# Pairwise bilinear embedding interactions followed by a three-layer MLP tower

A Trainium2 kernel in raw Bass, and a series of changes to it. Each change is traced through the code, then its result is given.

The kernel gathers `N` embeddings per row, forms one bilinear product per field pair, and feeds the pair sums and the dense columns in `z` to three dense layers. The pairs are cut into units of at most eight, walked from step `KS - 1` down to 0 with two fields per step. The tensor engine transposes a step's embeddings into `tpsum`, the scalar engine copies them to `xT`, and the tensor engine multiplies them with the parameter rows in `slab` into one of three `upsum` tiles. The vector engine multiplies each `upsum` tile with the partner embeddings into `prod_v` or `prod_s`, and the vector or scalar engine sums each product into `z`. Counting semaphores such as `slab_in`, `x_ready`, `u_ready`, `multiplied` and `reduced_s` order every hand-over and every reuse of a slot.

## The inputs

The reference program's inputs, by name, type and shape:

~~~text
dense_ctx: float32 [512, 16]
ids: int32 [512, 40]
tbl_0: float32 [1250, 64]
tbl_1: float32 [12500, 64]
tbl_2: float32 [12500, 64]
tbl_3: float32 [1250, 64]
tbl_4: float32 [125000, 64]
tbl_5: float32 [12500, 64]
tbl_6: float32 [12500, 64]
tbl_7: float32 [125000, 64]
tbl_8: float32 [1250, 64]
tbl_9: float32 [1000, 64]
tbl_10: float32 [1250, 64]
tbl_11: float32 [1000, 64]
tbl_12: float32 [1250, 64]
tbl_13: float32 [1250, 64]
tbl_14: float32 [1250, 64]
tbl_15: float32 [12500, 64]
tbl_16: float32 [12500, 64]
tbl_17: float32 [1250, 64]
tbl_18: float32 [1250, 64]
tbl_19: float32 [1250, 64]
tbl_20: float32 [1000, 64]
tbl_21: float32 [1000, 64]
tbl_22: float32 [1250, 64]
tbl_23: float32 [1250, 64]
tbl_24: float32 [12500, 64]
tbl_25: float32 [1000, 64]
tbl_26: float32 [125000, 64]
tbl_27: float32 [1250, 64]
tbl_28: float32 [1000, 64]
tbl_29: float32 [1250, 64]
tbl_30: float32 [1250, 64]
tbl_31: float32 [1250, 64]
tbl_32: float32 [1250, 64]
tbl_33: float32 [1000, 64]
tbl_34: float32 [1250, 64]
tbl_35: float32 [1250, 64]
tbl_36: float32 [1000, 64]
tbl_37: float32 [1000, 64]
tbl_38: float32 [1000, 64]
tbl_39: float32 [1000, 64]
W_top1: float32 [796, 512]
b_top1: float32 [512]
W_top2: float32 [512, 256]
b_top2: float32 [256]
W_top3: float32 [256, 1]
L0_rec_param: float32 [64, 780, 64]
~~~

## The kernel

This version passes the check below.

~~~python
import concourse.bass as bass
from concourse import mybir
from contextlib import ExitStack
F32 = mybir.dt.float32
U32 = mybir.dt.uint32
ALU = mybir.AluOpType
ACT = mybir.ActivationFunctionType
AX_X = mybir.AxisListType.X
P = 128
U_TILES = 3
SLABS = 3
X_SLOTS = 2
D_SLOTS = 2
A_SLOTS = 4
PAIRS = 8
def plan_units(N, E):
    def first_pair(i):
        return i * (N - 1) - i * (i - 1) // 2
    units = []
    busy = {"vector": 0.0, "scalar": 0.0}
    for k in range(N // 2 - 1, -1, -1):
        for i in (2 * k + 1, 2 * k):
            for j0 in range(i + 1, N, PAIRS):
                n = min(PAIRS, N - j0)
                for half in range(2):
                    busy["vector"] += 70 + 1.04 * 2 * n * E
                    cost = {"vector": 70 + 1.04 * 2 * n * E, "scalar": 2 * n * 220.0}
                    by = min(busy, key=lambda e: busy[e] + cost[e])
                    busy[by] += cost[by]
                    units.append({"k": k, "i": i, "j0": j0, "n": n, "half": half, "by": by,
                                  "pair": first_pair(i) + j0 - i - 1})
    return units
def pairwise_tower_kernel(nc, dense_ctx, ids, tables, param, W_top1, b_top1, W_top2, b_top2, W_top3, out):
    B, N = ids.shape
    E = tables[0].shape[1]
    BB = B // P
    NP = N * (N - 1) // 2
    DC = dense_ctx.shape[1]
    Z = NP + DC
    H1, H2 = W_top2.shape
    G = -(-Z // P)
    M1, M2 = H1 // P, H2 // P
    BANK = 512
    KS = N // 2
    LAST = G - 1
    assert BB == 4 and 2 * E == P and PAIRS * E == BANK and N % 2 == 0
    units = plan_units(N, E)
    NU = len(units)
    steps = [[u for u in range(NU) if units[u]["k"] == k] for k in range(KS)]
    def done_by(engine, u):
        return sum(1 for x in units[:u + 1] if x["by"] == engine)
    def group_units(g):
        lo, hi = g * P, min((g + 1) * P, NP)
        return max(u for u in range(NU) if units[u]["pair"] < hi and units[u]["pair"] + units[u]["n"] > lo)
    with ExitStack() as ctx:
        def sb(name, shape, dt=F32):
            return ctx.enter_context(nc.sbuf_tensor(name, shape, dt))
        def ps(name, shape):
            return ctx.enter_context(nc.psum_tensor(name, shape, F32))
        def sem(name):
            return ctx.enter_context(nc.semaphore(name))
        rows_id = sb("rows_id", [P, BB, N], ids.dtype)
        emb = sb("emb", [P, BB, N, E])
        xT = sb("xT", [P, X_SLOTS, B])
        slab = sb("slab", [P, SLABS, (N - 1) * E])
        prod_v = sb("prod_v", [P, D_SLOTS, 2 * BANK])
        prod_s = sb("prod_s", [P, A_SLOTS, 2 * BANK])
        z = sb("z", [P, BB, Z])
        zT = sb("zT", [P, G, B])
        w1 = sb("w1", [P, G, H1])
        w2 = sb("w2", [P, M1, H2])
        w3 = sb("w3", [P, M2])
        b1 = sb("b1", [P, M1])
        b2 = sb("b2", [P, M2])
        part = sb("part", [P, M1, B])
        h1 = sb("h1", [P, M1, B])
        h2 = sb("h2", [P, M2, B])
        yT = sb("yT", [1, B])
        ident = sb("ident", [P, P])
        upsum = [ps(f"upsum{t}", [P, 2, BANK]) for t in range(U_TILES)]
        tpsum = ps("tpsum", [P, B])
        mpsum = ps("mpsum", [P, B])
        ids_in = sem("ids_in")
        weights_in = sem("weights_in")
        dense_in = sem("dense_in")
        gathered = [sem(f"gathered{k}") for k in range(KS)]
        slab_in = [sem(f"slab_in{s}") for s in range(SLABS)]
        ident_zero = sem("ident_zero")
        ident_ready = sem("ident_ready")
        x_turned = sem("x_turned")
        x_ready = sem("x_ready")
        u_ready = sem("u_ready")
        multiplied = sem("multiplied")
        reduced_v = sem("reduced_v")
        reduced_s = sem("reduced_s")
        m_ready = sem("m_ready")
        m_taken = sem("m_taken")
        h1_ready = sem("h1_ready")
        sum_ready = sem("sum_ready")
        l1_done = sem("l1_done")
        l2_done = sem("l2_done")
        h2_ready = sem("h2_ready")
        y_done = sem("y_done")
        y_ready = sem("y_ready")
        stored = sem("stored")
        def step_before(k):
            return sum(len(steps[x]) for x in range(k + 1, KS))
        def group_rows(g):
            return min(P, Z - g * P)
        def slot(u):
            by = units[u]["by"]
            n = done_by(by, u) - 1
            ring = prod_v if by == "vector" else prod_s
            cols = 2 * units[u]["n"] * E
            return ring[:, n % (D_SLOTS if by == "vector" else A_SLOTS), 0:cols], n
        WEIGHTS = 16 * 6
        block = ctx.enter_context(nc.Block())
        @block.sync
        def _(sp):
            sp.dma_start(rows_id[:], ids.rearrange("(c p) f -> p c f", p=P)).then_inc(ids_in, 16)
            def load_slab(k):
                s = k % SLABS
                if k + SLABS < KS:
                    sp.wait_ge(u_ready, step_before(k + SLABS) + len(steps[k + SLABS]))
                for i in (2 * k, 2 * k + 1):
                    n = N - 1 - i
                    lo = (i % 2) * E
                    first = i * (N - 1) - i * (i - 1) // 2
                    if n:
                        sp.dma_start(slab[lo:lo + E, s, 0:n * E],
                                     param[:, first:first + n, :].rearrange("e q f -> e (q f)")).then_inc(slab_in[s], 16)
            for k in range(KS - 1, KS - 1 - SLABS, -1):
                load_slab(k)
            sp.dma_start(z[:, :, NP:Z], dense_ctx.rearrange("(c p) d -> p c d", p=P)).then_inc(dense_in, 16)
            sp.dma_start(w1[:, 0:LAST, :], W_top1[0:LAST * P, :].rearrange("(g p) n -> p g n", p=P)).then_inc(weights_in, 16)
            sp.dma_start(w1[0:group_rows(LAST), LAST, :], W_top1[LAST * P:Z, :]).then_inc(weights_in, 16)
            sp.dma_start(w2[:], W_top2.rearrange("(m p) n -> p m n", p=P)).then_inc(weights_in, 16)
            sp.dma_start(w3[:], W_top3).then_inc(weights_in, 16)
            sp.dma_start(b1[:], b_top1).then_inc(weights_in, 16)
            sp.dma_start(b2[:], b_top2).then_inc(weights_in, 16)
            for k in range(KS - 1 - SLABS, -1, -1):
                load_slab(k)
            sp.wait_ge(y_ready, 1)
            sp.dma_start(out.rearrange("b o -> o b"), yT[:]).then_inc(stored, 16)
            sp.wait_ge(stored, 16)
        @block.gpsimd
        def _(pool):
            pool.memset(ident[:], 0.0).then_inc(ident_zero, 1)
            pool.wait_ge(ident_zero, 1)
            pool.affine_select(out=ident[:], in_=ident[:], compare_op=ALU.not_equal, fill=1.0, base=0,
                               pattern=[[-1, P]], channel_multiplier=1).then_inc(ident_ready, 1)
            pool.wait_ge(ids_in, 16)
            for k in range(KS - 1, -1, -1):
                for f in (2 * k + 1, 2 * k):
                    for c in range(BB):
                        pool.indirect_dma_start(
                            emb[:, c, f, :], None, tables[f],
                            bass.IndirectOffsetOnAxis(ap=rows_id[:, c, f:f + 1].bitcast(U32), axis=0),
                        ).then_inc(gathered[k], 16)
        @block.tensor
        def _(pe):
            pe.wait_ge(ident_ready, 1)
            mm_count = [0]
            def turn_step(k):
                pe.wait_ge(gathered[k], 16 * 2 * BB)
                if k < KS - 1:
                    pe.wait_ge(x_ready, KS - 1 - k)
                for c in range(BB):
                    last = pe.transpose(tpsum[:, c * P:(c + 1) * P],
                                        emb[:, c, 2 * k:2 * k + 2, :].rearrange("p f e -> p (f e)"), ident[:])
                last.then_inc(x_turned, 1)
            def take_m():
                if mm_count[0]:
                    pe.wait_ge(m_taken, mm_count[0])
                mm_count[0] += 1
            def turn_group(g):
                u = group_units(g)
                if g == LAST:
                    pe.wait_ge(dense_in, 16)
                pe.wait_ge(reduced_v, done_by("vector", u))
                pe.wait_ge(reduced_s, done_by("scalar", u))
                take_m()
                for c in range(BB):
                    last = pe.transpose(mpsum[0:group_rows(g), c * P:(c + 1) * P],
                                        z[:, c, g * P:g * P + group_rows(g)], ident[:])
                last.then_inc(m_ready, 1)
            def layer1_part(m):
                if m == 0:
                    pe.wait_ge(weights_in, WEIGHTS)
                take_m()
                for g in range(LAST, 0, -1):
                    rows = group_rows(g)
                    last = pe.matmul(mpsum[:], w1[0:rows, g, m * P:(m + 1) * P], zT[0:rows, g, :],
                                     start=(g == LAST), stop=(g == 1))
                last.then_inc(m_ready, 1)
            after = {}
            for g in range(LAST, 0, -1):
                after.setdefault(min(group_units(g) + 8, NU - 1), []).append((turn_group, g))
            at = group_units(1) + 12
            for m in range(M1):
                after.setdefault(min(at + 3 * m, NU - 1), []).append((layer1_part, m))
            turn_step(KS - 1)
            for k in range(KS - 1, -1, -1):
                mine = steps[k]
                s, x = k % SLABS, k % X_SLOTS
                dmas = 1 if k == KS - 1 else 2
                before = sum(1 if q == KS - 1 else 2 for q in range(k + SLABS, KS, SLABS))
                pe.wait_ge(slab_in[s], 16 * (before + dmas))
                pe.wait_ge(x_ready, KS - k)
                turn_at = mine[max(0, len(mine) - 4)]
                for u in mine:
                    if u == turn_at and k > 0:
                        turn_step(k - 1)
                    d = units[u]
                    if u >= U_TILES:
                        pe.wait_ge(multiplied, u - U_TILES + 1)
                    lo = (d["i"] % 2) * E
                    c0 = (d["j0"] - d["i"] - 1) * E
                    for q in range(2):
                        c = 2 * d["half"] + q
                        last = pe.matmul(upsum[u % U_TILES][:, q, 0:d["n"] * E],
                                         xT[lo:lo + E, x, c * P:(c + 1) * P],
                                         slab[lo:lo + E, s, c0:c0 + d["n"] * E], start=True, stop=True)
                    last.then_inc(u_ready, 1)
                    for fn, arg in after.get(u, []):
                        fn(arg)
            turn_group(0)
            pe.wait_ge(m_taken, mm_count[0])
            pe.wait_ge(multiplied, NU)
            for m in range(M1):
                pe.matmul(upsum[m // 2][:, m % 2, :], w1[:, 0, m * P:(m + 1) * P], zT[:, 0, :],
                          start=True, stop=True).then_inc(l1_done, 1)
            for m in range(M1):
                pe.wait_ge(h1_ready, m + 1)
                for n in range(M2):
                    last = pe.matmul(upsum[2][:, n, :], w2[:, m, n * P:(n + 1) * P], h1[:, m, :],
                                     start=(m == 0), stop=(m == M1 - 1))
                    if m == M1 - 1:
                        last.then_inc(l2_done, 1)
            for n in range(M2):
                pe.wait_ge(h2_ready, n + 1)
                last = pe.matmul(mpsum[0:1, :], w3[:, n:n + 1], h2[:, n, :], start=(n == 0), stop=(n == M2 - 1))
            last.then_inc(y_done, 1)
        @block.vector
        def _(dve):
            pending = []
            def reduce(u):
                d = units[u]
                ring, n = slot(u)
                dve.wait_ge(multiplied, u + 1)
                c = 2 * d["half"]
                dve.tensor_reduce(z[:, c:c + 2, d["pair"]:d["pair"] + d["n"]],
                                  ring.rearrange("p (c q f) -> p c q f", c=2, f=E), AX_X, ALU.add).then_inc(reduced_v, 1)
            for u in range(NU):
                d = units[u]
                if u == 0 or units[u - 1]["k"] != d["k"]:
                    dve.wait_ge(gathered[d["k"]], 16 * 2 * BB)
                ring, n = slot(u)
                if d["by"] == "vector":
                    if n >= D_SLOTS:
                        dve.wait_ge(reduced_v, n - D_SLOTS + 1)
                elif n >= A_SLOTS:
                    dve.wait_ge(reduced_s, n - A_SLOTS + 1)
                dve.wait_ge(u_ready, u + 1)
                c = 2 * d["half"]
                w = d["n"] * E
                dve.tensor_tensor(ring.rearrange("p (c w) -> p c w", c=2), upsum[u % U_TILES][:, :, 0:w],
                                  emb[:, c:c + 2, d["j0"]:d["j0"] + d["n"], :].rearrange("p c j f -> p c (j f)"),
                                  ALU.mult).then_inc(multiplied, 1)
                if pending:
                    reduce(pending.pop(0))
                if d["by"] == "vector":
                    pending.append(u)
            for u in pending:
                reduce(u)
            for m in range(M1):
                dve.wait_ge(l1_done, m + 1)
                dve.wait_ge(m_taken, LAST + M1)
                dve.tensor_tensor(h1[:, m, :], upsum[m // 2][:, m % 2, :], part[:, m, :], ALU.add).then_inc(sum_ready, 1)
        @block.scalar
        def _(act):
            taken = [0]
            def copy_x(k):
                act.wait_ge(x_turned, KS - k)
                if k + X_SLOTS < KS:
                    act.wait_ge(u_ready, step_before(k + X_SLOTS) + len(steps[k + X_SLOTS]))
                act.activation(xT[:, k % X_SLOTS, :], tpsum[:], ACT.Copy).then_inc(x_ready, 1)
            def copy_group(g):
                taken[0] += 1
                act.wait_ge(m_ready, taken[0])
                rows = group_rows(g)
                act.activation(zT[0:rows, g, :], mpsum[0:rows, :], ACT.Copy).then_inc(m_taken, 1)
            def copy_part(m):
                taken[0] += 1
                act.wait_ge(m_ready, taken[0])
                if m == 0:
                    act.wait_ge(weights_in, WEIGHTS)
                act.activation(part[:, m, :], mpsum[:], ACT.Identity, bias=b1[:, m:m + 1]).then_inc(m_taken, 1)
            def reduce(u):
                d = units[u]
                ring, n = slot(u)
                act.wait_ge(multiplied, u + 1)
                for r in range(2):
                    for q in range(d["n"]):
                        at = (r * d["n"] + q) * E
                        last = act.activation(ring[:, at:at + E], ring[:, at:at + E], ACT.Copy,
                                              accum_out=z[:, 2 * d["half"] + r, d["pair"] + q:d["pair"] + q + 1])
                last.then_inc(reduced_s, 1)
            after = {}
            for g in range(LAST, 0, -1):
                after.setdefault(min(group_units(g) + 8, NU - 1), []).append((copy_group, g))
            at = group_units(1) + 12
            for m in range(M1):
                after.setdefault(min(at + 3 * m, NU - 1), []).append((copy_part, m))
            copy_x(KS - 1)
            late = []
            for k in range(KS - 1, -1, -1):
                mine = steps[k]
                turn_at = mine[max(0, len(mine) - 4)]
                for u in mine:
                    if u == turn_at and k > 0:
                        copy_x(k - 1)
                    for fn, arg in after.get(u, []):
                        late.append((fn, arg))
                    if units[u]["by"] == "scalar":
                        reduce(u)
                    while late:
                        fn, arg = late.pop(0)
                        fn(arg)
            copy_group(0)
            for m in range(M1):
                act.wait_ge(sum_ready, m + 1)
                act.activation(h1[:, m, :], h1[:, m, :], ACT.Relu).then_inc(h1_ready, 1)
            for n in range(M2):
                act.wait_ge(l2_done, n + 1)
                act.activation(h2[:, n, :], upsum[2][:, n, :], ACT.Relu, bias=b2[:, n:n + 1]).then_inc(h2_ready, 1)
            act.wait_ge(y_done, 1)
            act.activation(yT[:], mpsum[0:1, :], ACT.Copy).then_inc(y_ready, 1)
def kernel(**inputs):
    import numpy as np
    import concourse.bacc as bacc
    from concourse.bass_utils import run_bass_kernel_spmd
    nc = bacc.Bacc("TRN2", target_bir_lowering=False, num_devices=1)
    arrays = {}
    def give(name, a):
        a = np.ascontiguousarray(a)
        arrays[name] = a
        return nc.dram_tensor(name, a.shape, mybir.dt.from_np(a.dtype), kind="ExternalInput").ap()
    named = {n: give(n, inputs[n]) for n in ("dense_ctx", "ids", "W_top1", "W_top2")}
    for n in ("b_top1", "b_top2", "W_top3"):
        named[n] = give(n, np.asarray(inputs[n]).reshape(-1, P).T)
    n_fields = inputs["ids"].shape[1]
    tables = [give(f"tbl_{f}", inputs[f"tbl_{f}"]) for f in range(n_fields)]
    param = give("param", np.asarray(inputs["L0_rec_param"]).transpose(2, 1, 0))
    out = nc.dram_tensor("out", (inputs["ids"].shape[0], 1), F32, kind="ExternalOutput").ap()
    pairwise_tower_kernel(nc, tables=tables, param=param, out=out, **named)
    r = run_bass_kernel_spmd(nc, [arrays], core_ids=[0])
    return r.results[0]["out"]
~~~

## The check

Each version is built for the chip and then run in the instruction-level simulator with its race detector on. The run must end, and the outputs must be finite and agree with the reference within bounds. A version can fail by a data race (a PSUM bank conflict among them), a semaphore race, a deadlock, NaN or inf, wrong values, a read of memory that it has not written, or a refusal by the build. The simulator fills memory that was never written with NaN and refuses most reads of bytes that still belong to an earlier tile.

## Change 1, to the kernel above

~~~diff
--- before.py
+++ after.py
@@ -65,6 +65,7 @@
         slab = sb("slab", [P, SLABS, (N - 1) * E])
         prod_v = sb("prod_v", [P, D_SLOTS, 2 * BANK])
         prod_s = sb("prod_s", [P, A_SLOTS, 2 * BANK])
+        junk = sb("junk", [P, 2, E])
         z = sb("z", [P, BB, Z])
         zT = sb("zT", [P, G, B])
         w1 = sb("w1", [P, G, H1])
@@ -135,9 +136,9 @@
             sp.dma_start(w1[:, 0:LAST, :], W_top1[0:LAST * P, :].rearrange("(g p) n -> p g n", p=P)).then_inc(weights_in, 16)
             sp.dma_start(w1[0:group_rows(LAST), LAST, :], W_top1[LAST * P:Z, :]).then_inc(weights_in, 16)
             sp.dma_start(w2[:], W_top2.rearrange("(m p) n -> p m n", p=P)).then_inc(weights_in, 16)
-            sp.dma_start(w3[:], W_top3).then_inc(weights_in, 16)
-            sp.dma_start(b1[:], b_top1).then_inc(weights_in, 16)
-            sp.dma_start(b2[:], b_top2).then_inc(weights_in, 16)
+            sp.dma_start(w3[:], W_top3.rearrange("(m p) o -> p (m o)", p=P)).then_inc(weights_in, 16)
+            sp.dma_start(b1[:], b_top1.rearrange("(m p) -> p m", p=P)).then_inc(weights_in, 16)
+            sp.dma_start(b2[:], b_top2.rearrange("(m p) -> p m", p=P)).then_inc(weights_in, 16)
             for k in range(KS - 1 - SLABS, -1, -1):
                 load_slab(k)
             sp.wait_ge(y_ready, 1)
@@ -280,6 +281,7 @@
         @block.scalar
         def _(act):
             taken = [0]
+            junked = [0]
             def copy_x(k):
                 act.wait_ge(x_turned, KS - k)
                 if k + X_SLOTS < KS:
@@ -300,10 +302,12 @@
                 d = units[u]
                 ring, n = slot(u)
                 act.wait_ge(multiplied, u + 1)
+                if n:
+                    act.wait_ge(reduced_s, n)
                 for r in range(2):
                     for q in range(d["n"]):
                         at = (r * d["n"] + q) * E
-                        last = act.activation(ring[:, at:at + E], ring[:, at:at + E], ACT.Copy,
+                        last = act.activation(junk[:, r, :], ring[:, at:at + E], ACT.Copy,
                                               accum_out=z[:, 2 * d["half"] + r, d["pair"] + q:d["pair"] + q + 1])
                 last.then_inc(reduced_s, 1)
             after = {}
@@ -346,9 +350,7 @@
         a = np.ascontiguousarray(a)
         arrays[name] = a
         return nc.dram_tensor(name, a.shape, mybir.dt.from_np(a.dtype), kind="ExternalInput").ap()
-    named = {n: give(n, inputs[n]) for n in ("dense_ctx", "ids", "W_top1", "W_top2")}
-    for n in ("b_top1", "b_top2", "W_top3"):
-        named[n] = give(n, np.asarray(inputs[n]).reshape(-1, P).T)
+    named = {n: give(n, inputs[n]) for n in ("dense_ctx", "ids", "W_top1", "b_top1", "W_top2", "b_top2", "W_top3")}
     n_fields = inputs["ids"].shape[1]
     tables = [give(f"tbl_{f}", inputs[f"tbl_{f}"]) for f in range(n_fields)]
     param = give("param", np.asarray(inputs["L0_rec_param"]).transpose(2, 1, 0))
~~~

The change sends the scalar engine's reduction copies to a new buffer `junk`, adds a wait on `reduced_s`, and loads `W_top3`, `b_top1` and `b_top2` through rearranged views instead of host transposes. Two things are to be checked: whether the build accepts the rearranged loads of `w3`, `b1` and `b2`, and whether all writes to the same `junk[:, r, :]` are ordered.

`W_top3.rearrange("(m p) o -> p (m o)", p=P)` gives each partition elements that lie `P` = 128 apart, so the last dimension has step 128. The two bias views `"(m p) -> p m"` have the same step. The diff also removes the host's `.T`, which together with `np.ascontiguousarray` in `give` had made each partition's data one contiguous run. The Trainium skill's page "DMA: Bandwidth & Descriptors" states that a strided last dimension lowers to one descriptor per element. In this kernel the build takes such a load only with an explicit permission, and neither the `dma_start` lines nor a surrounding context gives one. The `w3` line is the first of the three in the sync block, so the build stops there.

In `reduce`, `act.wait_ge(reduced_s, n)` stands once, before the loops, and orders a unit after the previous scalar unit. Inside a unit, `d["n"]` activations write the same `junk[:, r, :]` with no wait between them. That is a second fault, but it shows only when the program executes, and a refused program never does.

Verdict: the build refuses it.

Result: the version was refused by the build.

~~~text
ValueError: Your last dimension for W_top3 ap.ap=[[1, 128], [128, 2]] isn't contiguous! This results in O(n) DMAs for 1 element each. Fix or silence with `dma_start(..., allow_slow_non_contiguous=True)` or `with nc.allow_non_contiguous_dma(reason=...)`, which add [1, 1] padding
  line 358, in kernel: pairwise_tower_kernel(nc, tables=tables, param=param, out=out, **named)
  line 119, in pairwise_tower_kernel: @block.sync
  line 139, in _: sp.dma_start(w3[:], W_top3.rearrange("(m p) o -> p (m o)", p=P)).then_inc(weights_in, 16)
~~~

## Change 2, to the kernel above

~~~diff
--- before.py
+++ after.py
@@ -61,7 +61,7 @@
             return ctx.enter_context(nc.semaphore(name))
         rows_id = sb("rows_id", [P, BB, N], ids.dtype)
         emb = sb("emb", [P, BB, N, E])
-        xT = sb("xT", [P, X_SLOTS, B])
+        xT = sb("xT", [P, X_SLOTS, 2, B])
         slab = sb("slab", [P, SLABS, (N - 1) * E])
         prod_v = sb("prod_v", [P, D_SLOTS, 2 * BANK])
         prod_s = sb("prod_s", [P, A_SLOTS, 2 * BANK])
@@ -86,6 +86,7 @@
         gathered = [sem(f"gathered{k}") for k in range(KS)]
         slab_in = [sem(f"slab_in{s}") for s in range(SLABS)]
         ident_zero = sem("ident_zero")
+        x_zeroed = sem("x_zeroed")
         ident_ready = sem("ident_ready")
         x_turned = sem("x_turned")
         x_ready = sem("x_ready")
@@ -122,13 +123,12 @@
                 s = k % SLABS
                 if k + SLABS < KS:
                     sp.wait_ge(u_ready, step_before(k + SLABS) + len(steps[k + SLABS]))
+                n = N - 1 - 2 * k
                 for i in (2 * k, 2 * k + 1):
-                    n = N - 1 - i
                     lo = (i % 2) * E
-                    first = i * (N - 1) - i * (i - 1) // 2
-                    if n:
-                        sp.dma_start(slab[lo:lo + E, s, 0:n * E],
-                                     param[:, first:first + n, :].rearrange("e q f -> e (q f)")).then_inc(slab_in[s], 16)
+                    first = i * (N - 1) - i * (i - 1) // 2 - i % 2
+                    sp.dma_start(slab[lo:lo + E, s, 0:n * E],
+                                 param[:, first:first + n, :].rearrange("e q f -> e (q f)")).then_inc(slab_in[s], 16)
             for k in range(KS - 1, KS - 1 - SLABS, -1):
                 load_slab(k)
             sp.dma_start(z[:, :, NP:Z], dense_ctx.rearrange("(c p) d -> p c d", p=P)).then_inc(dense_in, 16)
@@ -160,6 +160,7 @@
         @block.tensor
         def _(pe):
             pe.wait_ge(ident_ready, 1)
+            pe.wait_ge(x_zeroed, 1)
             mm_count = [0]
             def turn_step(k):
                 pe.wait_ge(gathered[k], 16 * 2 * BB)
@@ -214,13 +215,12 @@
                     d = units[u]
                     if u >= U_TILES:
                         pe.wait_ge(multiplied, u - U_TILES + 1)
-                    lo = (d["i"] % 2) * E
-                    c0 = (d["j0"] - d["i"] - 1) * E
+                    c0 = (d["j0"] - 2 * k - 1) * E
                     for q in range(2):
                         c = 2 * d["half"] + q
                         last = pe.matmul(upsum[u % U_TILES][:, q, 0:d["n"] * E],
-                                         xT[lo:lo + E, x, c * P:(c + 1) * P],
-                                         slab[lo:lo + E, s, c0:c0 + d["n"] * E], start=True, stop=True)
+                                         xT[:, x, d["i"] % 2, c * P:(c + 1) * P],
+                                         slab[:, s, c0:c0 + d["n"] * E], start=True, stop=True)
                     last.then_inc(u_ready, 1)
                     for fn, arg in after.get(u, []):
                         fn(arg)
@@ -243,6 +243,7 @@
             last.then_inc(y_done, 1)
         @block.vector
         def _(dve):
+            dve.memset(xT[:], 0.0).then_inc(x_zeroed, 1)
             pending = []
             def reduce(u):
                 d = units[u]
@@ -284,7 +285,9 @@
                 act.wait_ge(x_turned, KS - k)
                 if k + X_SLOTS < KS:
                     act.wait_ge(u_ready, step_before(k + X_SLOTS) + len(steps[k + X_SLOTS]))
-                act.activation(xT[:, k % X_SLOTS, :], tpsum[:], ACT.Copy).then_inc(x_ready, 1)
+                for half in range(2):
+                    rows = slice(half * E, (half + 1) * E)
+                    act.activation(xT[rows, k % X_SLOTS, half, :], tpsum[rows, :], ACT.Copy).then_inc(x_ready, 1)
             def copy_group(g):
                 taken[0] += 1
                 act.wait_ge(m_ready, taken[0])
@@ -312,6 +315,7 @@
             at = group_units(1) + 12
             for m in range(M1):
                 after.setdefault(min(at + 3 * m, NU - 1), []).append((copy_part, m))
+            act.wait_ge(x_zeroed, 1)
             copy_x(KS - 1)
             late = []
             for k in range(KS - 1, -1, -1):
~~~

The change gives `xT` a zero-padded half per field, loads both fields' slab rows on a common column origin, and runs each unit's matmuls over all 128 partitions. Two things are to be checked: whether the `slab_in` waits cover every load of a step, and whether the `x_ready` waits cover both half copies made by `copy_x`.

`load_slab` now issues two loads for every step, since the `if n:` is gone. At `k == KS - 1`, `n = N - 1 - 2 * k` is 1 for both fields, so slot `(KS - 1) % SLABS` receives two DMAs of 16 on its `slab_in`, 32 in all. The tensor block still has `dmas = 1 if k == KS - 1 else 2`, and `before` is 0, so it waits for 16. The Trainium skill's DMA page warns that with two DMAs in flight on one semaphore such a count does not tell which data has landed. Either load can meet the wait, while the matmuls read `slab[:, s, ...]` on all 128 partitions, the rows of both.

`copy_x` now adds 2 to `x_ready` per step, but `turn_step` waits for `KS - 1 - k` and the step for `KS - k`. Turning step `KS - 2` therefore waits for 1 and leaves the second half's read of `tpsum` open. This second fault is met later: the `slab_in` wait of step `KS - 1` precedes every wait on `x_ready` in the tensor block.

Verdict: it fails with a semaphore race.

Result: the version failed with a semaphore race.

~~~text
SemaphoreRace: PE (I-619) waits for semaphore $124 slab_in1 >= 16, which can be met by SP (I-53) (incremented it to 16) and also by SP (I-54) (incremented it to 32): on hardware the wait may pass after either.
~~~

## Change 3, to the kernel above

~~~diff
--- before.py
+++ after.py
@@ -61,7 +61,7 @@
             return ctx.enter_context(nc.semaphore(name))
         rows_id = sb("rows_id", [P, BB, N], ids.dtype)
         emb = sb("emb", [P, BB, N, E])
-        xT = sb("xT", [P, X_SLOTS, B])
+        xT = sb("xT", [P, X_SLOTS, 2, B])
         slab = sb("slab", [P, SLABS, (N - 1) * E])
         prod_v = sb("prod_v", [P, D_SLOTS, 2 * BANK])
         prod_s = sb("prod_s", [P, A_SLOTS, 2 * BANK])
@@ -86,6 +86,7 @@
         gathered = [sem(f"gathered{k}") for k in range(KS)]
         slab_in = [sem(f"slab_in{s}") for s in range(SLABS)]
         ident_zero = sem("ident_zero")
+        x_zeroed = sem("x_zeroed")
         ident_ready = sem("ident_ready")
         x_turned = sem("x_turned")
         x_ready = sem("x_ready")
@@ -122,13 +123,12 @@
                 s = k % SLABS
                 if k + SLABS < KS:
                     sp.wait_ge(u_ready, step_before(k + SLABS) + len(steps[k + SLABS]))
+                n = N - 1 - 2 * k
                 for i in (2 * k, 2 * k + 1):
-                    n = N - 1 - i
                     lo = (i % 2) * E
-                    first = i * (N - 1) - i * (i - 1) // 2
-                    if n:
-                        sp.dma_start(slab[lo:lo + E, s, 0:n * E],
-                                     param[:, first:first + n, :].rearrange("e q f -> e (q f)")).then_inc(slab_in[s], 16)
+                    first = i * (N - 1) - i * (i - 1) // 2 - i % 2
+                    sp.dma_start(slab[lo:lo + E, s, 0:n * E],
+                                 param[:, first:first + n, :].rearrange("e q f -> e (q f)")).then_inc(slab_in[s], 16)
             for k in range(KS - 1, KS - 1 - SLABS, -1):
                 load_slab(k)
             sp.dma_start(z[:, :, NP:Z], dense_ctx.rearrange("(c p) d -> p c d", p=P)).then_inc(dense_in, 16)
@@ -160,11 +160,12 @@
         @block.tensor
         def _(pe):
             pe.wait_ge(ident_ready, 1)
+            pe.wait_ge(x_zeroed, 1)
             mm_count = [0]
             def turn_step(k):
                 pe.wait_ge(gathered[k], 16 * 2 * BB)
                 if k < KS - 1:
-                    pe.wait_ge(x_ready, KS - 1 - k)
+                    pe.wait_ge(x_ready, 2 * (KS - 1 - k))
                 for c in range(BB):
                     last = pe.transpose(tpsum[:, c * P:(c + 1) * P],
                                         emb[:, c, 2 * k:2 * k + 2, :].rearrange("p f e -> p (f e)"), ident[:])
@@ -203,10 +204,8 @@
             for k in range(KS - 1, -1, -1):
                 mine = steps[k]
                 s, x = k % SLABS, k % X_SLOTS
-                dmas = 1 if k == KS - 1 else 2
-                before = sum(1 if q == KS - 1 else 2 for q in range(k + SLABS, KS, SLABS))
-                pe.wait_ge(slab_in[s], 16 * (before + dmas))
-                pe.wait_ge(x_ready, KS - k)
+                pe.wait_ge(slab_in[s], 32 * len(range(k, KS, SLABS)))
+                pe.wait_ge(x_ready, 2 * (KS - k))
                 turn_at = mine[max(0, len(mine) - 4)]
                 for u in mine:
                     if u == turn_at and k > 0:
@@ -214,13 +213,12 @@
                     d = units[u]
                     if u >= U_TILES:
                         pe.wait_ge(multiplied, u - U_TILES + 1)
-                    lo = (d["i"] % 2) * E
-                    c0 = (d["j0"] - d["i"] - 1) * E
+                    c0 = (d["j0"] - 2 * k - 1) * E
                     for q in range(2):
                         c = 2 * d["half"] + q
                         last = pe.matmul(upsum[u % U_TILES][:, q, 0:d["n"] * E],
-                                         xT[lo:lo + E, x, c * P:(c + 1) * P],
-                                         slab[lo:lo + E, s, c0:c0 + d["n"] * E], start=True, stop=True)
+                                         xT[:, x, d["i"] % 2, c * P:(c + 1) * P],
+                                         slab[:, s, c0:c0 + d["n"] * E], start=True, stop=True)
                     last.then_inc(u_ready, 1)
                     for fn, arg in after.get(u, []):
                         fn(arg)
@@ -243,6 +241,7 @@
             last.then_inc(y_done, 1)
         @block.vector
         def _(dve):
+            dve.memset(xT[:], 0.0).then_inc(x_zeroed, 1)
             pending = []
             def reduce(u):
                 d = units[u]
@@ -284,7 +283,9 @@
                 act.wait_ge(x_turned, KS - k)
                 if k + X_SLOTS < KS:
                     act.wait_ge(u_ready, step_before(k + X_SLOTS) + len(steps[k + X_SLOTS]))
-                act.activation(xT[:, k % X_SLOTS, :], tpsum[:], ACT.Copy).then_inc(x_ready, 1)
+                for half in range(2):
+                    rows = slice(half * E, (half + 1) * E)
+                    act.activation(xT[rows, k % X_SLOTS, half, :], tpsum[rows, :], ACT.Copy).then_inc(x_ready, 1)
             def copy_group(g):
                 taken[0] += 1
                 act.wait_ge(m_ready, taken[0])
@@ -312,6 +313,7 @@
             at = group_units(1) + 12
             for m in range(M1):
                 after.setdefault(min(at + 3 * m, NU - 1), []).append((copy_part, m))
+            act.wait_ge(x_zeroed, 1)
             copy_x(KS - 1)
             late = []
             for k in range(KS - 1, -1, -1):
~~~

The change zero-pads `xT` into two halves per slot, loads both fields' slab rows on a common column origin, contracts over all 128 partitions, and rewrites the related waits. Two things are to be checked: whether `x_zeroed` and `x_ready` order the memset and both half copies before the matmuls, and whether every `slab` column read was loaded on all partitions under `slab_in`.

`dve.memset(xT[:], 0.0)` opens the vector block and adds the only 1 to `x_zeroed`. The tensor block and the scalar block both wait for 1 before their first use of `xT`. `copy_x` then writes partitions 0–63 of half 0 and 64–127 of half 1, always the same rows, so the opposite rows stay zero when a slot is reused. Each call adds 2 to `x_ready`. The step waits for `2 * (KS - k)`, which includes both halves of its own copy, and `turn_step` waits for `2 * (KS - 1 - k)`, so `tpsum` is free. Reuse of a slot waits on `u_ready` for all units of step `k + X_SLOTS`.

Both loads of a step fill columns `0:n * E` with `n = N - 1 - 2 * k`. The odd field starts one pair early, so pair `(i, j)` lies at column block `j - 2 * k - 1` for both fields, which is `c0`. The last block read, `j = N - 1`, ends at `n * E`. Two loads add 32, and `32 * len(range(k, KS, SLABS))` counts every step that used the slot.

Verdict: it passes the check.

Result: the version passed the check.

## Change 4, on top of change 3

~~~diff
--- before.py
+++ after.py
@@ -213,7 +213,8 @@
                     d = units[u]
                     if u >= U_TILES:
                         pe.wait_ge(multiplied, u - U_TILES + 1)
-                    c0 = (d["j0"] - 2 * k - 1) * E
+                    lo = (d["i"] % 2) * E
+                    c0 = (d["j0"] - d["i"] - 1) * E
                     for q in range(2):
                         c = 2 * d["half"] + q
                         last = pe.matmul(upsum[u % U_TILES][:, q, 0:d["n"] * E],
~~~

The change computes the matmul's slab column `c0` from the unit's own field `i` instead of from `2 * k`, and defines `lo` again. Two things are to be checked: whether the zero halves of `xT` cancel the other field's `slab` rows at the columns read, and whether `c0` names the column where `load_slab` put the unit's first pair for both fields.

Half `d["i"] % 2` of `xT` holds field values only in its own 64 partitions and zeros from the memset in the other 64. `load_slab` fills columns `0:n * E` on both partition halves, and the new `c0` stays inside that range. The other field's rows are finite and are multiplied by zero, so they add nothing. `lo` is defined but not used.

For the odd field `i = 2 * k + 1`, `load_slab` takes `first = i * (N - 1) - i * (i - 1) // 2 - i % 2`, one pair before the field's own first pair. Pair `(i, j0)` therefore lies at block `j0 - 2 * k - 1`, which equals `j0 - i`. The new `c0` names block `j0 - i - 1`, one pair too early. Pair `(i, j)` is multiplied with the matrix of `(i, j - 1)`, and `(i, i + 1)` with that of `(2 * k, N - 1)`. For the even field `i = 2 * k` both formulas agree. No wait or address breaks, so the program ends, but every pair whose first field is odd enters `z` with another pair's matrix, and the output is wrong.

Verdict: it gives wrong values.

Result: the version gave wrong values.

~~~text
output 0 (512, 1): relative error 1.121e-01 (under 2e-2 is asked for); farthest at (285, 0): 0.07445283234119415 for 0.10367952287197113
~~~

## Change 5, on top of change 3

~~~diff
--- before.py
+++ after.py
@@ -313,7 +313,6 @@
             at = group_units(1) + 12
             for m in range(M1):
                 after.setdefault(min(at + 3 * m, NU - 1), []).append((copy_part, m))
-            act.wait_ge(x_zeroed, 1)
             copy_x(KS - 1)
             late = []
             for k in range(KS - 1, -1, -1):
~~~

The change removes the scalar engine's wait on `x_zeroed` before its first `copy_x`. Two things are to be checked: whether the tensor engine's wait on `x_zeroed`, passed on through `x_turned`, orders the vector memset of `xT` before every write in `copy_x`, and whether the matmuls still read the zero halves of `xT` only after that memset.

The tensor block waits for `x_zeroed` at 1 before anything but the wait on `ident_ready`. Only the vector memset adds to it. `turn_step(KS - 1)` comes after that wait, and its last transpose adds the first 1 to `x_turned`. The scalar engine's first `copy_x(KS - 1)` waits for `x_turned` at `KS - k` = 1, so it starts after a transpose that was itself issued after the memset had finished. The chain is memset, `x_zeroed`, transpose, `x_turned`, copy. Every later `copy_x` follows in the same scalar block and waits for a higher count of `x_turned`. No write by `copy_x` can meet the memset.

The matmuls are in the tensor block, behind its own `pe.wait_ge(x_zeroed, 1)`, so the zero halves are written before any of them reads. The halves with field values come under `pe.wait_ge(x_ready, 2 * (KS - k))`, which counts both activations of each step. `copy_x` never writes the opposite rows, so the zeros last. Both orders hold without the removed line.

Verdict: it passes the check.

Result: the version passed the check.

## Change 6, on top of change 3

~~~diff
--- before.py
+++ after.py
@@ -160,7 +160,6 @@
         @block.tensor
         def _(pe):
             pe.wait_ge(ident_ready, 1)
-            pe.wait_ge(x_zeroed, 1)
             mm_count = [0]
             def turn_step(k):
                 pe.wait_ge(gathered[k], 16 * 2 * BB)
~~~

The change removes the tensor engine's wait on `x_zeroed` at the start of its block. Two things are to be checked: whether every matmul that reads `xT` comes after an `x_ready` wait covering both half copies, and whether the scalar engine's wait on `x_zeroed`, passed on through `x_ready`, orders the vector memset before the tensor engine reads the zero halves.

The tensor block's first work is `turn_step(KS - 1)`, whose transposes read `emb` and `ident` and write `tpsum`; they do not touch `xT`. Only the unit matmuls read `xT`, and each step waits for `pe.wait_ge(x_ready, 2 * (KS - k))` before its first unit. `copy_x` adds 2 per step, one for each half, so step `KS - 1` waits for 2 and step 0 for `2 * KS`. Both half copies of the step are inside the count.

The scalar block keeps `act.wait_ge(x_zeroed, 1)` directly before `copy_x(KS - 1)`. The vector memset is the only writer of `x_zeroed`, so the first copy issues after all of `xT` is zero. Every increment of `x_ready` belongs to a copy behind that wait, and the first matmul needs two of them. The chain is memset, `x_zeroed`, copy, `x_ready`, matmul, and it covers the zero halves because the memset writes the whole buffer. Besides `x_zeroed`, the first copy waits only for `x_turned`, which the transposes supply without `xT`, so no circle arises.

Verdict: it passes the check.

Result: the version passed the check.
